# A change to a kernel

A Trainium2 kernel in raw Bass for eight cores. Each change is traced through the code before it is run; then its result is given, and at the end why.

## The inputs

From the reference program:

~~~python
kernel_name = 'mk_adaln_d1_jaxref_2048_6e315a'
~~~

The reference program's inputs, by name, type and shape, before any split over the cores:

~~~text
L0_attn_x: float32 [8, 2048, 2048]
L0_attn_Wq: float32 [2048, 2048]
L0_attn_Wk: float32 [2048, 2048]
L0_attn_Wv: float32 [2048, 2048]
L0_attn_Wo: float32 [2048, 2048]
L0_ffn_router_weight: float32 [8, 2048]
L0_ffn_gate_up_proj: float32 [8, 2816, 2048]
L0_ffn_down_proj: float32 [8, 2048, 1408]
L0_ffn_sh_gate_w: float32 [5632, 2048]
L0_ffn_sh_up_w: float32 [5632, 2048]
L0_ffn_sh_down_w: float32 [2048, 5632]
L0_ffn_shared_gate_w: float32 [1, 2048]
L0_c: float32 [8, 2048]
L0_wmod: float32 [2048, 12288]
~~~

## The kernel

This version passes the check below. Parts that the changes do not touch are left out, as marked.

~~~python
import contextlib
import numpy as np
import concourse.bass as bass
import concourse.mybir as mybir
from concourse.bass_utils import run_bass_kernel_spmd
F32 = mybir.dt.float32
F16 = mybir.dt.float16
I32 = mybir.dt.int32
I8 = mybir.dt.int8
AF = mybir.ActivationFunctionType
ALU = mybir.AluOpType
AX = mybir.AxisListType.X
KC = 16
S = 2048
D = 2048
EPS = 1e-5
DENOM = float(np.sqrt(np.float32(2048.0)) / np.float32(2048.0))
NE = 8
IM = 11
NQ = 4
NBANK = 8
RING_PANELS = ((3, 1), (3, 2))
RING_ATT = 5
RING_FFN = 7
NYST = 6
NPREV = 4
NFB = 14
NT = 16
SIZES = (4,) * 8 + (2,) * 4 + (1,) * 3
NSL = len(SIZES)
BASE = tuple(128 * sum(SIZES[:s]) for s in range(NSL))
ROWS = 128 * sum(SIZES)
NROWT = sum(SIZES)
MODC = {0: "sa", 1: "ca", 2: "ga", 3: "sb", 4: "cb", 5: "gb"}
MODF = (1, 2, 4, 5, 7, 8, 10, 11)
COLOF = {"sa": 0, "ca": 16, "sb": 32, "cb": 48}
SEMS = (
    "cons_in", "c_in", "cf_in", "smask_in", "rtsg_in", "siluc_ok", "silucb_ok",
    "group_done", "w_used", "mrow_ok", "modcol_ok", "gate_ok",
    "ln_stat", "ln_aggr", "rs_ok", "ln_rec", "xn_ok", "t1_ok", "hsc_ok",
    "k_ok", "kv_ok", "scan_ok", "vhat_ok", "wog_ok", "x1_ok", "t2_ok",
    "route", "sig_ok", "e2_ok", "gidx_ok",
    "sil_ok", "hid_ok", "ts_ok", "ssil_ok", "shid_ok", "y_ok", "yd_ok", "dw_in",
    "r_ok", "rsum_ok", "gated_ok", "base_ok", "ftmp_ok", "fin_ok", "eps_ok",
    "vv_ok", "mod_used",
)
def gate_or_up(q, n):
    return ("G", q, n // 2, "gu"[n % 2], (0, 1, 2, 3))
def program():
    p = []
    for q in range(8):
        p += [("LN", 2 * q), ("LN", 2 * q + 1), ("T1", q)]
        if q % 2 == 1:
            p += [("MOD", q // 2), ("COL", q // 2)]
    p += [("HSC",)]
    for f in range(16):
        for c in range(4):
            p += [("QKV", f, c)]
            if c == 0 and f - 1 in MODF and MODC[(4 + MODF.index(f - 1)) // 2] in COLOF:
                p += [("COL", 4 + MODF.index(f - 1))]
        if f in MODF:
            p += [("MOD", 4 + MODF.index(f))]
        if f >= 12:
            p += [("WOLD", 2 * (f - 12)), ("WOLD", 2 * (f - 12) + 1)]
    p += [("WOLD", n) for n in range(8, 16)]
    for t in range(4):
        p += [("WO", t, (0, 1))]
    for t in range(4):
        p += [("WO", t, (2, 3)), ("LN", 16 + t)]
    for t in range(4, 16):
        if t % 2 == 0:
            p += [("T2", t // 2 - 2)]
        p += [("WO", t, (0, 1, 2, 3)), ("LN", 16 + t)]
    p += [("T2", 6)]
    p += [("FFN",)]
# ... lines 76 to 90 left out
    for n, s in enumerate(order):
        nxt = order[n + 1] if n + 1 < NSL else None
        more = [("TS", nxt, t) for t in range(SIZES[nxt])] if nxt is not None else []
        for i in range(IM):
            slots += [("SG", s, i)]
            if i == 1 and nxt is not None:
                slots += [("GA", nxt, t) for t in range(min(2, SIZES[nxt]))]
        if nxt is not None:
            slots += more[:2]
        for pn in range(4):
            slots += [("SD", s, pn)]
            if pn == 0 and len(more) > 2:
                slots += [("GA", nxt, t) for t in range(2, len(more))]
            if pn == 2:
# ... lines 105 to 141 left out
def cover(steps):
    out = list(steps)
    for st in steps:
        if st[0] == "SG" and st[2] == 0:
            i = out.index(st)
            last = max((j for j in range(i) if out[j][0] == "TS" and out[j][1] == st[1]),
                       default=None)
            if last is not None and not any(x[0] in "GD" for x in out[last:i]):
                j = next((j for j in range(i, len(out)) if out[j][0] in "GD"), None)
                if j is not None:
                    out.insert(i, out.pop(j))
    return out
def spread(a, cost, b, time):
    suma, sumb = sum(map(cost, a)), sum(map(time, b))
    out, ia, done, at = [], 0, 0.0, 0.0
    for x in b:
        while ia < len(a) and done * sumb <= at * suma:
            done += cost(a[ia])
            out.append(a[ia])
            ia += 1
        out.append(x)
        at += time(x)
    return out + a[ia:]
def finals():
    return [(t, pn) for pn in range(4) for t in range(NT)]
# ... lines 167 to 169 left out
        self.place, self.turn, self.before = [], [], []
# ... lines 171 to 182 left out
                self.group(("mod", fs, 0), sem, by)
                self.group(("mod", fs, 1), sem, by)
# ... lines 185 to 252 left out
    def group(self, key, sem, by=1):
        self.count[sem] = self.count.get(sem, 0) + by
        self.g[key] = len(self.freed)
        self.freed.append((sem, self.count[sem]))
        self.last = len(self.freed)
    def use(self):
        self.wused += 1
        return "w_used", self.wused
    def weights(self, key, source, sem, value):
        n = self.load[key] = len(self.used)
        slot = self.next % self.ring
        self.next += 1
        self.place.append(slot)
        self.before.append(self.last_in.get(slot))
        self.turn.append(1 if self.before[n] is None else self.turn[self.before[n]] + 1)
        self.last_in[slot] = n
        self.used.append((sem, value))
        self.source.append(source)
R_COPY = 1
R_TOP = 17
R_RANK = R_TOP + 13
R_SLOT = 13
R_SLOTS = R_RANK + R_SLOT * NSL
R_TOK = R_SLOTS + 14
R_ALL = R_TOK + 4
def _build():
# ... lines 279 to 285 left out
    def dram(name, shape, dtype, kind="ExternalInput"):
        return nc.dram_tensor(name, shape, dtype, kind=kind).ap()
    X = dram("X", [S, D], F32)
    CC = dram("CC", [128, 16], F32)
    CONSTS = dram("CONSTS", [128, 384], F16)
    CF = dram("CF", [128, 42], F32)
    SMASK = dram("SMASK", [128, 128], F32)
    IOTA = dram("IOTA", [128, 144], F16)
    WQKV = dram("WQKV", [16, 3, 128, 2048], F32)
    WO = dram("WO", [16, 128, 2048], F32)
    WMOD = dram("WMOD", [12, 8, 128, 2048], F32)
    GUP = dram("GUP", [NE * 22 * 128, 2048], F32)
    DWA = dram("DWA", [NE * 8 * 128, 2048], F32)
    DWB = dram("DWB", [NE * 4 * 128, 1536], F32)
    SHGU = dram("SHGU", [88, 128, 2048], F32)
    SHD = dram("SHD", [4, 4, 128, 11, 512], F32)
    RTSG = dram("RTSG", [128, 144], F32)
    OUT = dram("OUT", [S, D], F32, "ExternalOutput")
    X1 = dram("X1", [S, D], F32, "Internal")
    H2N = dram("H2N", [S, D], F16, "Internal")
    Y = dram("Y", [ROWS, D], F16, "Internal")
    SH = dram("SH", [S, D], F16, "Internal")
    def sbuf(name, shape, dtype):
        return nc.alloc_sbuf_tensor(name, shape, dtype).ap()
    ra = sbuf("ra", [128, 104448], I8)
    rb = [sbuf("rb0", [128, 32768], I8), sbuf("rb1", [128, 32768], I8)]
    s1 = sbuf("s1", [128, 4096], I8)
    wring = sbuf("wring", [128, RING_FFN * 4096], I8)
    late = wring[:, RING_ATT * 4096:RING_FFN * 4096]
    gab = sbuf("gab", [128, 4096], I8)
    gb16 = sbuf("gb16", [128, 2048], F16)
    def carve(region, off, dtype, *shape):
        n = int(np.prod(shape)) * (2 if dtype == F16 else 4)
        ap = region[:, off:off + n].bitcast(dtype)
        if len(shape) == 2:
            ap = ap.rearrange("p (a b) -> p a b", b=shape[-1])
        if len(shape) == 3:
            ap = ap.rearrange("p (a b c) -> p a b c", b=shape[1], c=shape[2])
        return ap
    xt = [carve(rb[0], 8192 * i, F32, 2048) for i in range(4)]
    xn = [carve(late, 4096 * i, F16, 2048) for i in range(2)]
    silucb = carve(s1, 0, F16, KC, 128)
    mrow = carve(ra, 98304, F16, 1024)
    h1 = carve(ra, 0, F16, KC, 2048)
    kst = [carve(ra, 100352 + 1024 * i, F16, 512) for i in range(2)]
    kv = [carve(late, 2048 * i, F32, 512) for i in range(2)]
    kvt = [carve(late, 4096 + 2048 * i, F32, 512) for i in range(2)]
    mring = [carve(ra, 65536 + 4096 * i, F16, 2, 1024) for i in range(8)]
    vh = [carve(rb[i], 0, F16, KC, 1024) for i in range(2)]
    wo_t = [carve(ra, 65536, F16, KC, 512), carve(ra, 81920, F16, KC, 512),
            carve(ra, 0, F16, KC, 512), carve(ra, 16384, F16, KC, 512)]
    x1t = [carve(ra, 32768 + 8192 * i, F32, 2048) for i in range(4)]
    xn2 = [carve(late, 0, F16, 2048), carve(late, 4096, F16, 2048),
           carve(ra, 98304, F16, 2048), carve(s1, 0, F16, 2048)]
    ga16 = carve(gab, 0, F16, 2048)
    h2 = vh
    hid = carve(ra, 0, F16, IM, 2048)
    xg = carve(ra, 45056, F16, KC, 512)
    stag = [carve(ra, 61440 + 4096 * i, F16, 2048) for i in range(2)]
    hids = carve(ra, 69632, F16, IM, 512)
    yst = [carve(ra, 80896 + 1024 * i, F16, 512) for i in range(NYST)]
    sgt = [carve(ra, 87040 + 1024 * i, F16, 512) for i in range(4)]
    ssgt = [carve(ra, 91136 + 1024 * i, F16, 512) for i in range(2)]
    dw = carve(ra, 93184, F16, IM, 512)
    dr = [carve(wring, 12288 * i, F16, IM, 512) for i in range(2)]
    prev = [carve(s1, 1024 * i, F16, 512) for i in range(NPREV)]
    rt = ra[:, 69632:80896]
    lgt = carve(rt, 0, F32, NT, 9)
    rA = carve(rt, 1024, F32, NT, 8)
# ... lines 355 to 373 left out
    hif = carve(rt, 8576, F16, 2 * NT)
    ohl = carve(ra, 45056, F16, 2 * NT, 128)
    ohh = carve(ra, 53248, F16, 2 * NT, NROWT)
    idg = carve(gab, 0, I32, NSL, 22)
    ida = carve(gab, 1408, I32, NSL, 8)
# ... lines 379 to 384 left out
    rtsg = carve(gab, 2816, F16, 144)
    ya = [carve(ra, 45056 + 4096 * i, F16, 2048) for i in range(2)]
    yb = [carve(ra, 53248 + 4096 * i, F16, 2048) for i in range(2)]
    sht = [carve(ra, 61440 + 4096 * i, F16, 2048) for i in range(2)]
    x1h = [carve(ra, 69632 + 4096 * i, F32, 1024) for i in range(2)]
    gated = carve(s1, 0, F32, 1024)
    fbuf = [carve(ra, 45056 + 2048 * i, F32, 512) for i in range(NFB)]
    ftmp = [carve(ra, 45056 + 2048 * (NFB + i), F32, 512) for i in range(2)]
    cons = sbuf("cons", [128, 384], F16)
    ident, ones1, tri = cons[:, 0:128], cons[:, 128:256], cons[:, 256:384]
    cf = sbuf("cf", [128, 42], F32)
    idxw = cf[:, 0:8]
    bgu, bda, bdb = cf[:, 8:30], cf[:, 30:38], cf[:, 38:42]
    craw = sbuf("c_raw", [128, 16], F32)
    siluc = sbuf("silu_c", [128, 16], F16)
    modv = sbuf("modv", [128, 64], F32)
    stats = sbuf("stats", [128, 24], F32)
    mv = sbuf("mv", [128, 2], F32)
    rs = sbuf("rs", [128, 1], F32)
    rr = sbuf("rr", [128, 1], F32)
    eps = sbuf("eps", [128, 1], F32)
    ps = [stack.enter_context(nc.psum_tensor(f"ps{i}", [128, 512], F32)).ap()
          for i in range(NBANK)]
    sem = {n: stack.enter_context(nc.semaphore(n)) for n in SEMS}
    def sems(name, n):
        return [stack.enter_context(nc.semaphore(f"{name}{i}")) for i in range(n)]
    mod_in = sems("mod_in", 8)
    slot_in = sems("slot_in", RING_FFN)
    wo_in = sems("wo_in", 4)
    xt_in = sems("xt_in", 4)
    xr_in = sems("xr_in", 4)
    x1_sent = sems("x1_sent", 4)
    h2n_sent = sems("h2n_sent", 4)
    stag_in = sems("stag_in", 2)
    yst_sent = sems("yst_sent", NYST)
    dr_in = sems("dr_in", 2)
    prev_in = sems("prev_in", NPREV)
    yg_in = sems("yg_in", 2)
    sht_in = sems("sht_in", 2)
    x1h_in = sems("x1h_in", 2)
    base_sent = sems("base_sent", 2)
    fb_in = sems("fb_in", NFB)
    fb_sent = sems("fb_sent", NFB)
    def bank(key):
        return ps[pl.g[key] % NBANK]
    def bank16(key):
        return bank(key).bitcast(F16)
    def done(key):
        return pl.g[key] + 1
    def slot(n):
        s = pl.place[n]
        return wring[:, s * 4096:(s + 1) * 4096].bitcast(F16)
    def slot3(n, k, c):
        return slot(n)[:, 0:k * c].rearrange("p (k c) -> p k c", c=c)
    def vtile(t):
        return vh[t // 8], (t % 8) * 128
    LAST_QKV = done(("q", 15, 3))
    LAST_WO = done(("wo", 15, 3))
    LAST_SD = done(("sd", order[-1], 3, SIZES[order[-1]] - 1))
    LAST_TS = done(("ts", order[-1], SIZES[order[-1]] - 1, 1))
    N_Y = len(pl.y)
    def ysent(y):
        return yst_sent[y % NYST], 16 * (y // NYST + 1)
    def pe_program():
        pe = nc.tensor
        def wait_bank(key):
            g = pl.g[key]
            if g >= NBANK:
                name, value = pl.freed[g - NBANK]
                pe.wait_ge(sem[name], value)
        def wait_load(key):
            n = pl.load[key]
            pe.wait_ge(slot_in[pl.place[n]], 16 * pl.turn[n])
            return n
        def mod(fs):
            row = MODC[fs // 2] in COLOF
            a, b = bank(("mod", fs, 0)), bank(("mod", fs, 1))
            if row:
                a, b = a[0:1, :], b[0:1, :]
            else:
                pe.wait_ge(sem["silucb_ok"], 1)
            wait_bank(("mod", fs, 0))
            wait_bank(("mod", fs, 1))
            for kk in range(8):
                if fs < 4:
                    w = slot3(wait_load(("mod", fs, kk)), 2, 1024)
                else:
                    pe.wait_ge(mod_in[kk], 16 * (fs - 3))
                    w = mring[kk]
                for j in range(2):
                    k = 2 * kk + j
                    lhs = siluc[:, k:k + 1] if row else silucb[:, k, :]
                    ma = pe.matmul(a, lhs, w[:, j, 0:512], start=(k == 0), stop=(k == KC - 1))
                    mb = pe.matmul(b, lhs, w[:, j, 512:1024], start=(k == 0), stop=(k == KC - 1))
                if kk < 7:
                    mb.then_inc(sem["w_used" if fs < 4 else "mod_used"], 1)
            ma.then_inc(sem["group_done"], 1)
            mb.then_inc(sem["group_done"], 1)
        def col(fs):
            wait_bank(("col", fs))
            pe.wait_ge(sem["mrow_ok"], mrow_no[fs])
            for j in range(8):
                m = pe.matmul(bank(("col", fs))[:, j:j + 1], mrow[0:1, j * 128:(j + 1) * 128],
                              ones1[0:1, 0:1], start=True, stop=True)
            m.then_inc(sem["group_done"], 1)
        def t1(p):
            pe.wait_ge(sem["xn_ok"], 2 * p + 2)
            for b in range(4):
                wait_bank(("t1", p, b))
                for kk in range(4):
                    for j in range(2):
                        k = 4 * b + kk
                        m = pe.transpose(
                            bank16(("t1", p, b))[:, kk * 256 + j * 128:kk * 256 + (j + 1) * 128],
                            xn[j][:, k * 128:(k + 1) * 128], ident)
                m.then_inc(sem["group_done"], 1)
        def qkv(f, c):
            for w in "kvq":
                n = wait_load((w, f))
                wait_bank((w, f, c))
                for k in range(KC):
                    if f == 0 and c == 0 and w == "k":
                        pe.wait_ge(sem["hsc_ok"], k + 1)
                    m = pe.matmul(bank((w, f, c)), slot3(n, KC, 128)[:, k, :],
                                  h1[:, k, c * 512:(c + 1) * 512],
                                  start=(k == 0), stop=(k == KC - 1))
                m.then_inc(sem["group_done"], 1)
        def wo(t, pns):
            v, c0 = vtile(t)
            pe.wait_ge(sem["vhat_ok"], 64)
            for pn in pns:
                pe.wait_ge(wo_in[pn], 64)
                wait_bank(("wo", t, pn))
                for k in range(KC):
                    m = pe.matmul(bank(("wo", t, pn)), v[:, k, c0:c0 + 128], wo_t[pn][:, k, :],
                                  start=(k == 0), stop=(k == KC - 1))
                m.then_inc(sem["group_done"], 1)
        def t2(p):
            pe.wait_ge(sem["xn_ok"], 16 + 2 * p + 2)
            for b in range(4):
                wait_bank(("t2", p, b))
                for kk in range(4):
                    for j in range(2):
                        k = 4 * b + kk
                        m = pe.transpose(
                            bank16(("t2", p, b))[:, kk * 256 + j * 128:kk * 256 + (j + 1) * 128],
                            xn2[(2 * p + j) % 4][:, k * 128:(k + 1) * 128], ident)
                m.then_inc(sem["group_done"], 1)
        def router():
            pe.wait_ge(sem["t2_ok"], 128)
            pe.wait_ge(sem["rtsg_in"], 16)
            wait_bank("rt")
            for t in range(NT):
                v, c0 = vtile(t)
                for k in range(KC):
                    m = pe.matmul(bank("rt")[:, t * 16:t * 16 + 9], v[:, k, c0:c0 + 128],
                                  rtsg[:, k * 9:(k + 1) * 9], start=(k == 0),
                                  stop=(k == KC - 1))
            m.then_inc(sem["group_done"], 1)
        def prefix():
            wait_bank("pfx")
            pe.wait_ge(sem["route"], R_TOP)
            flat = rMh.rearrange("p a b -> p (a b)")
            pe.matmul(bank("pfx")[:, 0:128], tri, flat, start=True, stop=True)
            pe.matmul(bank("pfx")[:, 128:256], ones1, flat, start=True,
                      stop=True).then_inc(sem["group_done"], 1)
        def tokens():
            wait_bank("tk")
            pe.wait_ge(sem["route"], R_TOK)
            for j in range(2 * NT):
                m = pe.matmul(bank("tk")[:, 0:NROWT], ohl[:, j, :], ohh[:, j, :],
                              start=(j == 0), stop=(j == 2 * NT - 1))
            m.then_inc(sem["group_done"], 1)
        def gate_up(q, i, w, cs):
            n = wait_load((w, q, i))
            for c in cs:
                if q == 0 and i == 0:
                    pe.wait_ge(sem["t2_ok"], 32 * (c + 1))
                wait_bank((w, q, i, c))
                v = h2[c // 2]
                for k in range(KC):
                    m = pe.matmul(bank((w, q, i, c)), slot3(n, KC, 128)[:, k, :],
                                  v[:, k, (c % 2) * 512:(c % 2 + 1) * 512],
                                  start=(k == 0), stop=(k == KC - 1))
                m.then_inc(sem["group_done"], 1)
        def slot_tr(s, t):
            m = pl.tileno[s, t]
            pe.wait_ge(stag_in[m % 2], 16 * (m // 2 + 1))
            for b in range(2):
                wait_bank(("ts", s, t, b))
                for kk in range(8):
                    k = 8 * b + kk
                    x = pe.transpose(bank16(("ts", s, t, b))[:, kk * 128:(kk + 1) * 128],
                                     stag[m % 2][:, k * 128:(k + 1) * 128], ident)
                x.then_inc(sem["group_done"], 1)
        def slot_gate_up(s, i):
            wd = SIZES[s] * 128
            pe.wait_ge(sem["ts_ok"], KC * (pl.tileno[s, SIZES[s] - 1] + 1))
            for w in ("sg", "su"):
                n = wait_load((w, s, i))
                wait_bank((w, s, i))
                for k in range(KC):
                    m = pe.matmul(bank((w, s, i))[:, 0:wd], slot3(n, KC, 128)[:, k, :],
                                  xg[:, k, 0:wd], start=(k == 0), stop=(k == KC - 1))
                m.then_inc(sem["group_done"], 1)
        def slot_down(s, pn):
            pe.wait_ge(sem["shid_ok"], IM * (pl.slotno[s] + 1))
            n = [wait_load(("sd", s, pn, kg)) for kg in range(3)]
            for t in range(SIZES[s]):
                wait_bank(("sd", s, pn, t))
                for k in range(IM):
                    m = pe.matmul(bank(("sd", s, pn, t)), hids[:, k, t * 128:(t + 1) * 128],
                                  slot(n[k // 4])[:, (k % 4) * 512:(k % 4 + 1) * 512],
                                  start=(k == 0), stop=(k == IM - 1))
                m.then_inc(sem["group_done"], 1)
        def shared_down(q, pn):
# ... lines 601 to 604 left out
            else:
                w = dw
                pe.wait_ge(sem["dw_in"], 48 * (4 * q + pn + 1 - (2 if (q, pn) == (3, 3) else 0)))
            for t in range(NT):
                wait_bank(("d", q, pn, t))
# ... lines 610 to 612 left out
                m.then_inc(sem["group_done"], 1)
# ... lines 614 to 649 left out
    def act_program():
        act = nc.scalar
        nrow = [0]
        def ln(t):
            act.wait_ge(sem["ln_aggr"], t + 1)
            act.activation(rs, mv[:, 1:2], AF.Sqrt, bias=eps).then_inc(sem["rs_ok"], 1)
        def mod(fs):
            if MODC[fs // 2] not in COLOF:
                return
            if nrow[0]:
                act.wait_ge(sem["modcol_ok"], nrow[0])
            nrow[0] += 1
            for h in range(2):
                act.wait_ge(sem["group_done"], done(("mod", fs, h)))
                act.copy(mrow[0:1, h * 512:(h + 1) * 512],
                         bank(("mod", fs, h))[0:1, :]).then_inc(sem["mrow_ok"], 1)
        def t1(p):
            for b in range(4):
                act.wait_ge(sem["group_done"], done(("t1", p, b)))
                act.copy(h1[:, 4 * b:4 * b + 4, p * 256:(p + 1) * 256],
                         bank16(("t1", p, b)).rearrange("p (k c) -> p k c", c=256)).then_inc(
                             sem["t1_ok"], 1)
        def qkv(f, c):
            n = f * 4 + c
            act.wait_ge(sem["group_done"], done(("k", f, c)))
            if n >= 2:
                act.wait_ge(sem["kv_ok"], n - 1)
            act.copy(kst[n % 2], bank(("k", f, c))).then_inc(sem["k_ok"], 1)
        def t2(p):
            v, c0 = vh[p // 4], (p % 4) * 256
            act.wait_ge(sem["modcol_ok"], 8)
            for k in range(KC):
                b = k // 4
                if k % 4 == 0:
                    act.wait_ge(sem["group_done"], done(("t2", p, b)))
                act.activation(v[:, k, c0:c0 + 256],
                               bank16(("t2", p, b))[:, (k % 4) * 256:(k % 4 + 1) * 256],
                               AF.Identity,
                               bias=modv[:, COLOF["sb"] + k:COLOF["sb"] + k + 1],
                               scale=modv[:, COLOF["cb"] + k:COLOF["cb"] + k + 1]).then_inc(
                                   sem["t2_ok"], 1)
        def top():
            act.wait_ge(sem["route"], R_COPY)
            act.activation(sig, lgt[:, :, 8], AF.Sigmoid).then_inc(sem["sig_ok"], 1)
            act.wait_ge(sem["route"], 13)
            act.activation(v16[4], v16[3], AF.Exp).then_inc(sem["e2_ok"], 1)
        def gate(q, i, cs):
            for c in cs:
                n = (q * IM + i) * 4 + c
                act.wait_ge(sem["group_done"], done(("g", q, i, c)))
                if n >= 4:
                    act.wait_ge(sem["hid_ok"], n - 3)
                act.activation(sgt[c], bank(("g", q, i, c)), AF.Silu).then_inc(sem["sil_ok"], 1)
        def slot_gate_up(s, i):
            n = pl.slotno[s] * IM + i
            wd = SIZES[s] * 128
            act.wait_ge(sem["group_done"], done(("sg", s, i)))
            if n >= 2:
                act.wait_ge(sem["shid_ok"], n - 1)
            act.activation(ssgt[n % 2][:, 0:wd], bank(("sg", s, i))[:, 0:wd],
                           AF.Silu).then_inc(sem["ssil_ok"], 1)
        def wait_yst(y):
            if y >= NYST:
                act.wait_ge(*ysent(y - NYST))
        def slot_down(s, pn):
            for t in range(SIZES[s]):
                y = pl.y["sd", s, pn, t]
                act.wait_ge(sem["group_done"], done(("sd", s, pn, t)))
                wait_yst(y)
                act.copy(yst[y % NYST], bank(("sd", s, pn, t))).then_inc(sem["y_ok"], 1)
        def shared_down(pn):
            for t in range(NT):
                y = pl.y["d", 0, pn, t]
                act.wait_ge(sem["group_done"], done(("d", 0, pn, t)))
                wait_yst(y)
                act.activation(yst[y % NYST], bank(("d", 0, pn, t)), AF.Copy,
                               scale=sig[:, t:t + 1]).then_inc(sem["y_ok"], 1)
# ... lines 727 to 729 left out
        for st in prog:
            kind, a = st[0], st[1:]
            if kind == "LN":
                ln(*a)
            elif kind == "MOD":
                mod(*a)
            elif kind == "T1":
                t1(*a)
            elif kind == "QKV":
                qkv(*a)
            elif kind == "T2":
                t2(*a)
            elif kind == "R" and a[0] == "top":
                top()
            elif kind == "G" and a[2] == "g":
                gate(a[0], a[1], a[3])
            elif kind == "SG":
                slot_gate_up(*a)
            elif kind == "SD":
                slot_down(*a)
            elif kind == "D" and a[0] == 0:
                shared_down(a[1])
    def dve_program():
        dve = nc.vector
        rn = [0]
        gates = [0]
        nh = [0]
        def ln(t):
            src, n = (xt[t % 4], t) if t < 16 else (x1t[t % 4], t - 16)
            if t < 16:
                dve.wait_ge(xt_in[t % 4], 16 * (t // 4 + 1))
            else:
                dve.wait_ge(sem["x1_ok"], x1_no[n])
            if t:
                dve.wait_ge(sem["ln_aggr"], t)
            for j in range(4):
                m = dve.bn_stats(stats[:, 6 * j:6 * j + 6], src[:, 512 * j:512 * (j + 1)])
            m.then_inc(sem["ln_stat"], 1)
            dve.wait_ge(sem["ln_stat"], t + 1)
            if t:
                dve.wait_ge(sem["xn_ok"], t)
            dve.bn_aggr(mv, stats).then_inc(sem["ln_aggr"], 1)
            dve.wait_ge(sem["rs_ok"], t + 1)
            dve.reciprocal(rr, rs).then_inc(sem["ln_rec"], 1)
            dve.wait_ge(sem["ln_rec"], t + 1)
            if t < 16:
                dst = xn[t % 2]
                if t >= 2:
                    dve.wait_ge(sem["group_done"], done(("t1", t // 2 - 1, 3)))
            else:
                dst = xn2[n % 4]
                if n >= 4:
                    dve.wait_ge(sem["group_done"], done(("t2", n // 2 - 2, 3)))
                    dve.wait_ge(h2n_sent[n % 4], 16 * (n // 4))
            dve.tensor_scalar(dst, src, mv[:, 0:1], rr, op0=ALU.subtract,
                              op1=ALU.mult).then_inc(sem["xn_ok"], 1)
        def mod(fs):
            if MODC[fs // 2] in COLOF:
                return
            dst = ga16 if MODC[fs // 2] == "ga" else gb16
            for h in range(2):
                o = (fs % 2) * 1024 + h * 512
                g = dst[:, o:o + 512]
                b = bank(("mod", fs, h))
                dve.wait_ge(sem["group_done"], done(("mod", fs, h)))
                dve.tensor_scalar(g, b, 0.0, 2.0, op0=ALU.is_ge, op1=ALU.mult).then_inc(
                    sem["gate_ok"], 1)
                dve.wait_ge(sem["gate_ok"], gates[0] + 1)
                dve.scalar_tensor_tensor(b, g, -1.0, b, op0=ALU.add, op1=ALU.mult).then_inc(
                    sem["gate_ok"], 1)
                dve.wait_ge(sem["gate_ok"], gates[0] + 2)
                dve.tensor_single_scalar(b, b, 0.25, ALU.max).then_inc(sem["gate_ok"], 1)
                dve.wait_ge(sem["gate_ok"], gates[0] + 3)
                dve.scalar_tensor_tensor(g, g, -1.0, b, op0=ALU.add, op1=ALU.mult).then_inc(
                    sem["gate_ok"], 1)
                gates[0] += 4
        def col(fs):
            v = MODC[fs // 2]
            c0 = COLOF[v] + 8 * (fs % 2)
            dve.wait_ge(sem["group_done"], done(("col", fs)))
            dve.tensor_single_scalar(modv[:, c0:c0 + 8], bank(("col", fs))[:, 0:8],
                                     1.0 if v in ("ca", "cb") else 0.0, ALU.add).then_inc(
                                         sem["modcol_ok"], 1)
        def hscale():
            dve.wait_ge(sem["t1_ok"], 32)
            dve.wait_ge(sem["modcol_ok"], 4)
            for k in range(KC):
                dve.tensor_scalar(h1[:, k, :], h1[:, k, :],
                                  modv[:, COLOF["ca"] + k:COLOF["ca"] + k + 1],
                                  modv[:, COLOF["sa"] + k:COLOF["sa"] + k + 1],
                                  op0=ALU.mult, op1=ALU.add).then_inc(sem["hsc_ok"], 1)
        def qkv(f, c):
            n = f * 4 + c
            dve.wait_ge(sem["k_ok"], n + 1)
            dve.wait_ge(sem["group_done"], done(("v", f, c)))
            if n >= 2:
                dve.wait_ge(sem["scan_ok"], n - 1)
            dve.tensor_mul(kv[n % 2], kst[n % 2], bank(("v", f, c))).then_inc(sem["kv_ok"], 1)
            dve.wait_ge(sem["kv_ok"], n + 1)
            if n >= 2:
                dve.wait_ge(sem["vhat_ok"], n - 1)
            if n:
                dve.wait_ge(sem["scan_ok"], n)
            start = kvt[(n - 1) % 2][:, 511:512] if c else 0.0
            dve.tensor_tensor_scan(kvt[n % 2], kv[n % 2],
                                   ones1[:, 0:1].broadcast_to([128, 512]), start,
                                   op0=ALU.add, op1=ALU.mult).then_inc(sem["scan_ok"], 1)
            dve.wait_ge(sem["scan_ok"], n + 1)
            dve.wait_ge(sem["group_done"], done(("q", f, c)))
            dve.scalar_tensor_tensor(vh[c // 2][:, f, (c % 2) * 512:(c % 2 + 1) * 512],
                                     bank(("q", f, c)), DENOM, kvt[n % 2], op0=ALU.mult,
                                     op1=ALU.mult).then_inc(sem["vhat_ok"], 1)
        def wo(t, pns):
            for pn in pns:
# ... lines 844 to 846 left out
                dve.wait_ge(sem["group_done"], done(("wo", t, pn)))
# ... lines 848 to 850 left out
                dve.wait_ge(xr_in[t % 4], 16 * (t // 4 + 1))
                dve.tensor_tensor(x1t[t % 4][:, cols], b, x1t[t % 4][:, cols],
                                  op=ALU.add).then_inc(sem["x1_ok"], 1)
            x1_no[t] = nh[0]
        def seq(inst):
            inst.then_inc(sem["route"], 1)
            rn[0] += 1
            dve.wait_ge(sem["route"], rn[0])
        def wide(v):
            return v.unsqueeze(2).broadcast_to([128, NT, 8])
        def wide8(v):
            return v.unsqueeze(1).broadcast_to([128, NT, 8])
# ... lines 863 to 865 left out
            dve.wait_ge(sem["group_done"], done("rt"))
            dve.wait_ge(sem["group_done"], done(("t2", 7, 3)))
# ... lines 868 to 889 left out
            dve.wait_ge(sem["group_done"], done("pfx"))
# ... lines 891 to 932 left out
        def pos():
# ... lines 934 to 956 left out
            seq(dve.tensor_scalar(exs, exs, -1.0, 8.0, op0=ALU.mult, op1=ALU.add))
            def ids(dst, n, base):
                e = exs.unsqueeze(2).broadcast_to([128, NSL, n])
                b = base.unsqueeze(1).broadcast_to([128, NSL, n])
                seq(dve.scalar_tensor_tensor(dst, e, 128.0 * n, b, op0=ALU.mult, op1=ALU.add))
# ... lines 962 to 964 left out
        def slot_tokens():
            dve.wait_ge(sem["group_done"], done("tk"))
            dve.tensor_copy(gidx, bank("tk")[:, 0:NROWT]).then_inc(sem["gidx_ok"], 1)
        def gated_up(q, i, cs):
            if q == 0 and i == 8:
                for j in range(4):
                    dve.wait_ge(x1_sent[j], 64)
            for c in cs:
                n = (q * IM + i) * 4 + c
                dve.wait_ge(sem["sil_ok"], n + 1)
                dve.wait_ge(sem["group_done"], done(("u", q, i, c)))
                dve.tensor_mul(hid[:, i, c * 512:(c + 1) * 512], sgt[c],
                               bank(("u", q, i, c))).then_inc(sem["hid_ok"], 1)
        def slot_tr(s, t):
            for k in range(KC):
                if k % 8 == 0:
                    dve.wait_ge(sem["group_done"], done(("ts", s, t, k // 8)))
                dve.tensor_scalar(xg[:, k, t * 128:(t + 1) * 128],
                                  bank16(("ts", s, t, k // 8))[:, (k % 8) * 128:(k % 8 + 1) * 128],
                                  modv[:, COLOF["cb"] + k:COLOF["cb"] + k + 1],
                                  modv[:, COLOF["sb"] + k:COLOF["sb"] + k + 1],
                                  op0=ALU.mult, op1=ALU.add).then_inc(sem["ts_ok"], 1)
        def slot_gate_up(s, i):
            n = pl.slotno[s] * IM + i
            wd = SIZES[s] * 128
            dve.wait_ge(sem["ssil_ok"], n + 1)
            dve.wait_ge(sem["group_done"], done(("su", s, i)))
            dve.tensor_mul(hids[:, i, 0:wd], ssgt[n % 2][:, 0:wd],
                           bank(("su", s, i))[:, 0:wd]).then_inc(sem["shid_ok"], 1)
        def shared_more(q, pn):
            for t in range(NT):
                y = pl.y["d", q, pn, t]
                n = ((q - 1) * 4 + pn) * NT + t
                dve.wait_ge(sem["group_done"], done(("d", q, pn, t)))
                dve.wait_ge(prev_in[n % NPREV], 16 * (n // NPREV + 1))
                dve.wait_ge(*ysent(y - NYST))
                dve.scalar_tensor_tensor(yst[y % NYST], bank(("d", q, pn, t)), sig[:, t:t + 1],
                                         prev[n % NPREV], op0=ALU.mult, op1=ALU.add).then_inc(
                                             sem["yd_ok"], 1)
# ... lines 1004 to 1034 left out
                dve.wait_ge(sem["group_done"], done(("d", 3, pn, t)))
# ... lines 1036 to 1043 left out
        dve.memset(eps, EPS).then_inc(sem["eps_ok"], 1)
        dve.wait_ge(sem["siluc_ok"], 1)
        dve.tensor_copy(silucb, siluc.unsqueeze(2).broadcast_to([128, KC, 128])).then_inc(
            sem["silucb_ok"], 1)
        dve.wait_ge(sem["cons_in"], 16)
        dve.wait_ge(sem["cf_in"], 16)
        for st in prog:
            kind, a = st[0], st[1:]
            if kind == "LN":
                ln(*a)
            elif kind == "MOD":
                mod(*a)
            elif kind == "COL":
                col(*a)
            elif kind == "HSC":
                hscale()
            elif kind == "QKV":
                qkv(*a)
            elif kind == "WO":
                wo(*a)
            elif kind == "R":
                {"top": top, "rank": rank, "slot": greedy, "pos": pos}[a[0]](*a[1:])
            elif kind == "G" and a[2] == "u":
                gated_up(a[0], a[1], a[3])
            elif kind == "TK":
                slot_tokens()
            elif kind == "TS":
                slot_tr(*a)
            elif kind == "SG":
                slot_gate_up(*a)
            elif kind == "B":
                base(*a)
            elif kind == "D" and a[0] in (1, 2):
                shared_more(*a)
            elif kind == "D" and a[0] == 3:
                finish(a[1])
    def pool_program():
        gp = nc.gpsimd
        def column(ids):
            return bass.IndirectOffsetOnAxis(ap=ids, axis=0)
        def load(key):
# ... lines 1085 to 1088 left out
            elif pl.place[n] == RING_ATT:
                gp.wait_ge(sem["group_done"], done(("t2", 7, 3)))
                for i in range(4):
                    gp.wait_ge(h2n_sent[i], 64)
                gp.dma_start(rtsg, RTSG).then_inc(sem["rtsg_in"], 16)
            src = pl.source[n]
            what = src[0]
            dst = slot(n)
            into = slot_in[pl.place[n]]
            if what == "WMOD":
                gp.dma_start(dst, WMOD[src[1], src[2]]).then_inc(into, 16)
            elif what == "QKV":
                gp.dma_start(dst, WQKV[src[1], src[2]]).then_inc(into, 16)
            elif what == "SHGU":
                gp.dma_start(dst, SHGU[src[1]]).then_inc(into, 16)
            elif what == "GU":
                s, j = src[1:]
                gp.indirect_dma_start(dst, None, GUP, column(idg[:, s, j:j + 1]),
                                      bounds_check=gup_end,
                                      oob_is_err=False).then_inc(
                    into, 16)
            elif src[3] < 2:
                s, pn, kg = src[1:]
                gp.indirect_dma_start(dst, None, DWA,
                                      column(ida[:, s, 2 * pn + kg:2 * pn + kg + 1]),
                                      bounds_check=dwa_end, oob_is_err=False).then_inc(
# ... lines 1115 to 1121 left out
        def mod_load(fs, kk):
            if fs > 4 and kk < 7:
                gp.wait_ge(sem["mod_used"], 7 * (fs - 5) + kk + 1)
            elif fs > 4:
                gp.wait_ge(sem["group_done"], done(("mod", fs - 1, 1)))
            gp.dma_start(mring[kk], WMOD[fs, kk].rearrange(
                "p (j c) -> p j c", c=1024)).then_inc(mod_in[kk], 16)
        def wo_load(n):
            pn, kg = n // 4, n % 4
            if n == 0:
                gp.wait_ge(sem["group_done"], done(("mod", 11, 1)))
            if n == 8:
                gp.wait_ge(sem["group_done"], LAST_QKV)
            gp.dma_start(wo_t[pn][:, 4 * kg:4 * kg + 4, :],
                         WO[n].rearrange("p (k c) -> p k c", c=512)).then_inc(wo_in[pn], 16)
        def gather(s, t):
            m = pl.tileno[s, t]
            row = BASE[s] // 128 + t
            if m == 0:
                gp.wait_ge(sem["route"], R_ALL)
                gp.wait_ge(sem["gidx_ok"], 1)
                for j in range(4):
                    gp.wait_ge(x1_sent[j], 64)
            if m >= 2:
                gp.wait_ge(sem["group_done"], done(("ts", *tiles[m - 2], 1)))
            gp.indirect_dma_start(stag[m % 2], None, H2N, column(gidx[:, row:row + 1])).then_inc(
                stag_in[m % 2], 16)
        def down_load(q, pn):
            if (q, pn) in RING_PANELS:
                dst, into = dr[pn - 1], dr_in[pn - 1]
                gp.wait_ge(sem["group_done"], done(("u", 3, IM - 1, 3)))
            else:
                dst, into = dw, sem["dw_in"]
                if (q, pn) == (3, 3):
                    gp.wait_ge(sem["group_done"], done(("d", 3, 0, NT - 1)))
                elif q or pn:
                    gp.wait_ge(sem["group_done"], done(("d", q - (pn == 0), (pn - 1) % 4, NT - 1)))
            for k0, k1 in ((0, 4), (4, 8), (8, IM)):
                gp.dma_start(dst[:, k0:k1, :], SHD[q, pn][:, k0:k1, :]).then_inc(into, 16)
        def y_gather(t):
            if t == 0:
                gp.wait_ge(sem["group_done"], LAST_SD)
                for y in range(N_Y - NYST, N_Y):
                    gp.wait_ge(*ysent(y))
            if t >= 2:
                gp.wait_ge(sem["rsum_ok"], t - 1)
            gp.indirect_dma_start(ya[t % 2], None, Y, column(posi[:, 0, t:t + 1])).then_inc(
                yg_in[t % 2], 16)
            gp.indirect_dma_start(yb[t % 2], None, Y, column(posi[:, 1, t:t + 1])).then_inc(
                yg_in[t % 2], 16)
# ... lines 1172 to 1175 left out
        for st in prog:
            kind, a = st[0], st[1:]
            if kind == "MOD":
                for kk in range(8):
                    if a[0] < 4:
                        load(("mod", a[0], kk))
                    else:
                        mod_load(a[0], kk)
            elif kind == "QKV":
                if a[1] == 0:
                    for w in "kvq":
# ... lines 1187 to 1192 left out
            elif kind == "GA":
                gather(*a)
            elif kind == "SG":
                load(("sg", *a))
                load(("su", *a))
            elif kind == "SD":
                for kg in range(3):
                    load(("sd", *a, kg))
            elif kind == "DL":
                down_load(*a)
            elif kind == "B":
                y_gather(*a)
    def sp_program():
        sp = nc.sync
        def x_load(t):
            if t >= 4:
                sp.wait_ge(sem["xn_ok"], t - 3)
            sp.dma_start(xt[t % 4], X[t * 128:(t + 1) * 128, :]).then_inc(xt_in[t % 4], 16)
        def x_again(t):
            if t >= 4:
                sp.wait_ge(x1_sent[t % 4], 16 * (t // 4))
                sp.wait_ge(sem["xn_ok"], 16 + t - 3)
            sp.dma_start(x1t[t % 4], X[t * 128:(t + 1) * 128, :]).then_inc(xr_in[t % 4], 16)
        def ln2_out(t):
            sp.wait_ge(sem["x1_ok"], 8 + 2 * (t + 1) if t < 4 else 16 + 4 * (t - 3))
            sp.dma_start(X1[t * 128:(t + 1) * 128, :], x1t[t % 4]).then_inc(x1_sent[t % 4], 16)
            sp.wait_ge(sem["xn_ok"], 16 + t + 1)
            sp.dma_start(H2N[t * 128:(t + 1) * 128, :], xn2[t % 4]).then_inc(h2n_sent[t % 4], 16)
            if t + 4 < 16:
                x_again(t + 4)
        ny = {"y_ok": 0, "yd_ok": 0}
        def y_store(y, dst, name):
            ny[name] += 1
            sp.wait_ge(sem[name], ny[name])
            sp.dma_start(dst, yst[y % NYST]).then_inc(yst_sent[y % NYST], 16)
        def prev_load(q, pn, t):
            n = ((q - 1) * 4 + pn) * NT + t
            if n == 0:
                sp.wait_ge(sem["t2_ok"], 128)
                sp.wait_ge(h2n_sent[3], 64)
            if n >= NPREV:
                sp.wait_ge(sem["yd_ok"], n - NPREV + 1)
            sp.wait_ge(*ysent(pl.y["d", q - 1, pn, t]))
            sp.dma_start(prev[n % NPREV],
                         SH[t * 128:(t + 1) * 128, pn * 512:(pn + 1) * 512]).then_inc(
                             prev_in[n % NPREV], 16)
        def x1_half(n):
            t, h = n // 2, n % 2
            if n >= 2:
                sp.wait_ge(base_sent[n % 2], 16 * (n // 2))
            sp.dma_start(x1h[n % 2], X1[t * 128:(t + 1) * 128,
                                        h * 1024:(h + 1) * 1024]).then_inc(x1h_in[n % 2], 16)
        def sh_load(t):
            if t >= 2:
                sp.wait_ge(sem["gated_ok"], 2 * t - 2)
            sp.dma_start(sht[t % 2], SH[t * 128:(t + 1) * 128, :]).then_inc(sht_in[t % 2], 16)
        def base(t):
            if t == 0:
                sp.wait_ge(sem["group_done"], LAST_SD)
# ... lines 1252 to 1266 left out
        def f_load(e):
            t, pn = fin[e]
            if e == 0:
                for i in range(2):
                    sp.wait_ge(base_sent[i], 16 * NT)
            if e >= NFB:
                sp.wait_ge(fb_sent[e % NFB], 16 * (e // NFB))
            sp.dma_start(fbuf[e % NFB],
                         X1[t * 128:(t + 1) * 128, pn * 512:(pn + 1) * 512]).then_inc(
                             fb_in[e % NFB], 16)
        def f_store(e):
            t, pn = fin[e]
            sp.wait_ge(sem["fin_ok"], e + 1)
            sp.dma_start(OUT[t * 128:(t + 1) * 128, pn * 512:(pn + 1) * 512],
                         fbuf[e % NFB]).then_inc(fb_sent[e % NFB], 16)
# ... lines 1282 to 1286 left out
        sp.wait_ge(sem["group_done"], LAST_QKV)
# ... lines 1288 to 1294 left out
                sp.wait_ge(sem["group_done"], done(("t2", 7, 3)))
# ... lines 1296 to 1332 left out
_NC_CACHE = []
def _get_nc():
    if not _NC_CACHE:
        _NC_CACHE.append(_build())
    return _NC_CACHE[0]
def _prep_inputs(ins):
# ... lines 1339 to 1343 left out
    def panels(w):
        n = w.shape[0] // 128
        return w.T.reshape(16, 128, n, 128).transpose(2, 1, 0, 3).reshape(n, 128, 2048)
    p = np.arange(128, dtype=np.float32)[:, None]
    cf = np.concatenate([
        np.tile(8.0 - np.arange(8, dtype=np.float32), (128, 1)),
# ... lines 1350 to 1360 left out
    shared = {
# ... lines 1362 to 1365 left out
        "SMASK": np.tile((np.arange(128) % 16 != 0).astype(np.float32), (128, 1)),
        "IOTA": np.concatenate(
            [np.tile(np.arange(128), (128, 1)),
# ... lines 1369 to 1390 left out
def kernel(**ins):
    in_maps = _prep_inputs(ins)
    nc = _get_nc()
    res = run_bass_kernel_spmd(nc, in_maps, core_ids=list(range(8)))
    outs = [np.asarray(res.results[b]["OUT"]) for b in range(8)]
    return np.ascontiguousarray(np.stack(outs)).astype(np.float32)
~~~

## The check

Each version is built for the chip and then run in the instruction-level simulator with its race detector on. The run must end, and the outputs must be finite and agree with the reference within bounds. A version can fail by a data race, a semaphore race, a deadlock, NaN or inf, wrong values, a read of memory that it has not written, or a refusal by the build. The simulator fills memory that was never written with NaN and refuses most reads of bytes that still belong to an earlier tile.

## Change 1, to the kernel above

~~~diff
--- before.py
+++ after.py
@@ -48,12 +48,17 @@
     return ("G", q, n // 2, "gu"[n % 2], (0, 1, 2, 3))
 def program():
     p = []
-    for q in range(8):
-        p += [("LN", 2 * q), ("LN", 2 * q + 1), ("T1", q)]
-        if q % 2 == 1:
-            p += [("MOD", q // 2), ("COL", q // 2)]
-    p += [("HSC",)]
-    for f in range(16):
+    for q in range(2):
+        for t in (4 * q, 4 * q + 2):
+            p += [("LN", t), ("LN", t + 1), ("T1", t // 2)]
+        p += [("MOD", q), ("COL", q)]
+    for fs in (2, 3):
+        p += [("MOD", fs), ("COL", fs)]
+    p += [("HSC", 0), ("HSC", 1)] + [("LN", t) for t in range(8, 12)]
+    p += [("QKV", 0, 0), ("QKV", 0, 1), ("T1", 4), ("T1", 5), ("HSC", 2)]
+    p += [("LN", t) for t in range(12, 16)]
+    p += [("QKV", 0, 2), ("T1", 6), ("T1", 7), ("HSC", 3), ("QKV", 0, 3)]
+    for f in range(1, 16):
         for c in range(4):
             p += [("QKV", f, c)]
             if c == 0 and f - 1 in MODF and MODC[(4 + MODF.index(f - 1)) // 2] in COLOF:
@@ -322,8 +327,10 @@
         if len(shape) == 3:
             ap = ap.rearrange("p (a b c) -> p a b c", b=shape[1], c=shape[2])
         return ap
-    xt = [carve(rb[0], 8192 * i, F32, 2048) for i in range(4)]
-    xn = [carve(late, 4096 * i, F16, 2048) for i in range(2)]
+    xt = ([carve(rb[0], 8192 * i, F32, 2048) for i in range(1, 4)]
+          + [carve(rb[1], 8192 * i, F32, 2048) for i in range(1, 3)])
+    xn = ([carve(ra, 90112 + 4096 * i, F16, 2048) for i in range(2)]
+          + [carve(rb[1], 24576 + 4096 * i, F16, 2048) for i in range(2)])
     silucb = carve(s1, 0, F16, KC, 128)
     mrow = carve(ra, 98304, F16, 1024)
     h1 = carve(ra, 0, F16, KC, 2048)
@@ -411,7 +418,7 @@
     mod_in = sems("mod_in", 8)
     slot_in = sems("slot_in", RING_FFN)
     wo_in = sems("wo_in", 4)
-    xt_in = sems("xt_in", 4)
+    xt_in = sems("xt_in", 5)
     xr_in = sems("xr_in", 4)
     x1_sent = sems("x1_sent", 4)
     h2n_sent = sems("h2n_sent", 4)
@@ -496,15 +503,15 @@
                         k = 4 * b + kk
                         m = pe.transpose(
                             bank16(("t1", p, b))[:, kk * 256 + j * 128:kk * 256 + (j + 1) * 128],
-                            xn[j][:, k * 128:(k + 1) * 128], ident)
+                            xn[(2 * p + j) % 4][:, k * 128:(k + 1) * 128], ident)
                 m.then_inc(sem["group_done"], 1)
         def qkv(f, c):
             for w in "kvq":
                 n = wait_load((w, f))
                 wait_bank((w, f, c))
                 for k in range(KC):
-                    if f == 0 and c == 0 and w == "k":
-                        pe.wait_ge(sem["hsc_ok"], k + 1)
+                    if f == 0 and w == "k":
+                        pe.wait_ge(sem["hsc_ok"], KC * c + k + 1)
                     m = pe.matmul(bank((w, f, c)), slot3(n, KC, 128)[:, k, :],
                                   h1[:, k, c * 512:(c + 1) * 512],
                                   start=(k == 0), stop=(k == KC - 1))
@@ -755,9 +762,9 @@
         gates = [0]
         nh = [0]
         def ln(t):
-            src, n = (xt[t % 4], t) if t < 16 else (x1t[t % 4], t - 16)
+            src, n = (xt[t % 5], t) if t < 16 else (x1t[t % 4], t - 16)
             if t < 16:
-                dve.wait_ge(xt_in[t % 4], 16 * (t // 4 + 1))
+                dve.wait_ge(xt_in[t % 5], 16 * (t // 5 + 1))
             else:
                 dve.wait_ge(sem["x1_ok"], x1_no[n])
             if t:
@@ -773,9 +780,9 @@
             dve.reciprocal(rr, rs).then_inc(sem["ln_rec"], 1)
             dve.wait_ge(sem["ln_rec"], t + 1)
             if t < 16:
-                dst = xn[t % 2]
-                if t >= 2:
-                    dve.wait_ge(sem["group_done"], done(("t1", t // 2 - 1, 3)))
+                dst = xn[t % 4]
+                if t >= 4:
+                    dve.wait_ge(sem["group_done"], done(("t1", t // 2 - 2, 3)))
             else:
                 dst = xn2[n % 4]
                 if n >= 4:
@@ -810,12 +817,12 @@
             dve.tensor_single_scalar(modv[:, c0:c0 + 8], bank(("col", fs))[:, 0:8],
                                      1.0 if v in ("ca", "cb") else 0.0, ALU.add).then_inc(
                                          sem["modcol_ok"], 1)
-        def hscale():
-            dve.wait_ge(sem["t1_ok"], 32)
+        def hscale(c):
+            dve.wait_ge(sem["t1_ok"], 8 * (c + 1))
             dve.wait_ge(sem["modcol_ok"], 4)
             for k in range(KC):
-                dve.tensor_scalar(h1[:, k, :], h1[:, k, :],
-                                  modv[:, COLOF["ca"] + k:COLOF["ca"] + k + 1],
+                part = h1[:, k, c * 512:(c + 1) * 512]
+                dve.tensor_scalar(part, part, modv[:, COLOF["ca"] + k:COLOF["ca"] + k + 1],
                                   modv[:, COLOF["sa"] + k:COLOF["sa"] + k + 1],
                                   op0=ALU.mult, op1=ALU.add).then_inc(sem["hsc_ok"], 1)
         def qkv(f, c):
@@ -1056,7 +1063,7 @@
             elif kind == "COL":
                 col(*a)
             elif kind == "HSC":
-                hscale()
+                hscale(*a)
             elif kind == "QKV":
                 qkv(*a)
             elif kind == "WO":
@@ -1205,9 +1212,11 @@
     def sp_program():
         sp = nc.sync
         def x_load(t):
-            if t >= 4:
-                sp.wait_ge(sem["xn_ok"], t - 3)
-            sp.dma_start(xt[t % 4], X[t * 128:(t + 1) * 128, :]).then_inc(xt_in[t % 4], 16)
+            if t >= 5:
+                sp.wait_ge(sem["xn_ok"], t - 4)
+            if t == 8:
+                sp.wait_ge(sem["group_done"], done(("mod", 2, 1)))
+            sp.dma_start(xt[t % 5], X[t * 128:(t + 1) * 128, :]).then_inc(xt_in[t % 5], 16)
         def x_again(t):
             if t >= 4:
                 sp.wait_ge(x1_sent[t % 4], 16 * (t // 4))
~~~

### Trace

1. Hunks in order.
 - `program()`: reorders LN, T1, MOD, COL; splits `("HSC",)` into four; interleaves QKV f=0 with LN 8..15 and T1 4..7; the main loop starts at f=1.
 - `xt`: 5 buffers, rb0 8192..32768 and rb1 8192..24576. `xn`: 4 buffers, ra 90112..98304 and rb1 24576..32768.
 - `xt_in`: 5 semaphores.
 - PE `t1`: `xn[(2 * p + j) % 4]`.
 - PE `qkv`: waits `hsc_ok` at `KC * c + k + 1` for every c of f=0.
 - DVE `ln`: modulus 5 for `xt`, modulus 4 for `xn`, wait on T1 `t // 2 - 2`.
 - `hscale(c)`: 512 columns, `t1_ok` at 8(c+1); dispatch passes `*a`.
 - SP `x_load`: `xn_ok` at t-4, plus a `group_done` wait at t=8.

2. Program coverage. q=0 gives LN 0,1,T1 0, LN 2,3,T1 1, MOD 0, COL 0. q=1 gives LN 4,5,T1 2, LN 6,7,T1 3, MOD 1, COL 1. Then come MOD 2, COL 2, MOD 3, COL 3, HSC 0, HSC 1, LN 8..11, QKV(0,0), QKV(0,1), T1 4, T1 5, HSC 2, LN 12..15, QKV(0,2), T1 6, T1 7, HSC 3, QKV(0,3). LN order is 0..15, which the `t + 1` counts of `ln_stat`, `ln_aggr` and `xn_ok` need. QKV n runs 0,1,2,3 in order. Skipping f=0 in the loop loses no MOD or COL, since 0 is not in `MODF` and neither is -1. The planner's walk in `__init__` is partly left out; the printed engines dispatch from one `prog`.

3. Do five `xt` slots recycle safely? t=5 writes `xt[0]` after `xn_ok` >= 1, which the `tensor_scalar` of LN 0 raises on completion. The earlier `bn_stats` of that tile finished before `ln_stat`. t=10 waits for 6, so LN 5 is done; t=15 waits for 11, so LN 10 is done. Semaphore: slot 0 gets t=0,5,10,15 and waits 16,32,48,64; slot 3 gets 3,8,13 and waits 16,32,48. Each slot has one DMA in flight, so no increment from another DMA can fill a count. Slot reuse is ordered by `sp.wait_ge(sem["xn_ok"], t - 4)`.

4. Do four `xn` slots recycle safely? LN 4 and LN 5 write `xn[0]`, `xn[1]` after done(("t1",0,3)); T1 0 read exactly those. LN 10 writes `xn[2]` after T1 3, which read (6+j)%4 = 2,3. LN 15 writes `xn[3]` after T1 5, which read 2,3. T1 7 reads (14+j)%4 = 2,3, written by LN 14 and 15, and waits `xn_ok` >= 16. Writer and reader agree on names.

5. Does an `xn` buffer collide in `ra`? 90112 = 65536 + 6*4096, so `xn[0]` and `xn[1]` are exactly `mring[6]` and `mring[7]`. The end, 98304, is where `mrow` starts, so there is no overlap there. `mod_load(4, kk)` has no wait of its own: both branches need `fs > 4`. What precedes it on the Pool queue? MOD 4 comes after QKV f=1, whose k, v, q loads are issued at c=0. Weight loads number 32 for MOD 0..3, then 32,33,34 for f=0 and 35,36,37 for f=1. With the five-slot ring (slots 5 and 6 are `late`, holding `kv` and `kvt`), load 37 takes slot 2, last filled by load 32, the k weights of f=0.

6. Following that: load 37 must not overwrite the k weights before their last use, the k group of QKV(0,3). The wait itself sits in the left-out lines of `load`, but that ring reuse is unchanged and the plan records a release per load. The k group of (0,3) waits `hsc_ok` >= 49..64, which HSC 3 raises after `t1_ok` >= 32, which ACT raises after T1 7. All readers of `xn` are then finished. Pool issues MOD 4 after load 37's wait, so the `mring` DMAs come after.

7. Collisions in rb0 and rb1. `vh` row f is 2048 bytes at 2048*f in each region. QKV f=0 writes 0..2048 while LN 12..15 still use `xt`, which now begins at 8192 in both regions. Row 4 is the first at 8192, written at QKV(4,·), after LN 0..15 on DVE and after HSC 3's wait for `t1_ok` >= 32, which follows T1 7's wait for `xn_ok` >= 16. `xn[2]`, `xn[3]` at rb1 24576 meet only rows 12..15. Their last reader, T1 7, precedes every later q group that DVE awaits. The old `xn` in `late` would have met `kv`; the new one leaves `late` to `kv` and `kvt`.

8. Split scaling. T1 p writes h1 columns 256p..256p+255, so block c is p=2c, 2c+1, and eight ACT increments per block give `t1_ok` 8,16,24,32. HSC 2 waits 24, with T1 0..5 issued before it. The scale needs `modcol_ok` 4: sa is fs 0,1 and ca is fs 2,3, all placed before HSC 0. `hsc_ok` rises 16 per block; QKV(0,2) k waits 33..48. The v and q matmuls follow k on PE, so they are covered. Concurrent ACT and DVE writes to columns 1024 on touch other bytes than the PE reads of c=0,1. In and out of `part` are the same pattern, so the partial-overlap hazard the Trainium skill gives for the 2-port mode, where input and output are offset, is absent.

9. Deadlock through order? DVE runs HSC 0, HSC 1, LN 8..11, QKV(0,0), QKV(0,1), HSC 2. LN 8 needs T1 2 done and x_load(8); that waits done(("mod",2,1)). MOD 2 on PE follows T1 0..3 and COL 1 and needs `xn_ok` only up to 8, so no cycle arises. Could SP still owe CC or CONSTS behind it? The DVE preamble waits `siluc_ok`, `cons_in`, `cf_in` before any LN; the old x_load(4) needed `xn_ok` 1, so those loads were never behind x_load(4). `sp_program`'s loop is left out.

10. Banks. Number QKV(0,0) and (0,1) groups 0..5, T1 4 6..9, T1 5 10..13, QKV(0,2) 14..16, T1 6 17..20, T1 7 21..24, QKV(0,3) from 25. Group 13 waits for release of 5, q(0,1), which DVE does before HSC 2. Group 14 waits for 6, copied by ACT in T1 4. Group 22 waits for 14, k(0,2), copied by ACT before its T1 6. LN 12 waits T1 4, issued on PE ahead of QKV(0,2). Every wait points backwards in one shared order.

11. `mrow` with consecutive MODs: ACT MOD 3 waits `modcol_ok` 3, raised after COL 2 has read the row. MOD 2 waits for 2 likewise. `kst` and `kvt` are untouched by the interposed LN, and the scan carry for n=2 still reads `kvt[1]` from n=1.

12. Weighing. No fault was met in buffers, counts or order. The riskiest new access is `xn[0:2]` under `mring[6:8]` with an unguarded first `mod_load`; it closes on load 37's reuse of load 32's slot together with `pe.wait_ge(sem["hsc_ok"], KC * c + k + 1)`. What remains is in left-out lines of `load` and `sp_program`. The forecast is a pass.

Verdict before the run: it passes the check (chance of passing: 87 in 100).

### Result

The version passed the check. It also gave the right result on a Trainium2 chip.

## Why change 1 passed

A near version failed with a data race:

~~~text
RaceCondition: Single-core race (core 0)
WRITE(wring) without proper synchronization with prior op READ(wring) which is PE instruction #385, but this WRITE is only synchronized with PE instructions through #320.
Prior Instruction I-535 :  PE Matmult out=[dt.float16@ps2_set:[[1024, 128], [1, 128]]] in=[dt.float16@cons_set:[[384, 128], [1, 128]], dt.float16@wring_set+10240:[[14336, 128], [1, 128]]] start_tensor_calc=True stop_tensor_calc=True is_transpose=True tile_size=(128, 128) tile_position=(0, 0) 
[cut]
~~~

From that version to this one:

~~~diff
--- before.py
+++ after.py
@@ -330,5 +330,5 @@
     xt = ([carve(rb[0], 8192 * i, F32, 2048) for i in range(1, 4)]
           + [carve(rb[1], 8192 * i, F32, 2048) for i in range(1, 3)])
-    xn = ([carve(late, 4096 * i, F16, 2048) for i in range(2)]
+    xn = ([carve(ra, 90112 + 4096 * i, F16, 2048) for i in range(2)]
           + [carve(rb[1], 24576 + 4096 * i, F16, 2048) for i in range(2)])
     silucb = carve(s1, 0, F16, KC, 128)
~~~

It could most easily have broken in the first two `xn` buffers. LN 8 to 11 now precede `("QKV", 0, 0)`, and T1 4 follows `("QKV", 0, 1)`, so `xn[0]` must survive two QKV blocks. Those blocks write `kv` and `kvt`, both carved from `late`. The line that keeps it right is `carve(ra, 90112 + 4096 * i, F16, 2048)`.

The near version kept `xn[0:2]` in `late`. The message reads f16 offset 10240, byte 20480, which is `RING_ATT * 4096`, the start of `late`. Counting PE matmuls and transposes: T1 0 to 3 give 128, four MOD/COL pairs 40 each, 288 in all. The k and v groups of (0,0) end at 304 and 320, and QKV(0,1) ends at 384. So #385 is T1 4's first transpose of `xn[0]`. A write ordered only through #320 is likely the `tensor_mul` into `kv[0]`, which waits `done(("v", f, c))`; the printed part of the message does not name the writer.

In the kernel before the change every T1 came before HSC, and QKV(0,0) waited on `hsc_ok`, so `late` could serve both. The deciding rule, from code and message: a write must be ordered with every read of the same bytes.

The trace in hindsight. Step 7 decided it: "The old `xn` in `late` would have met `kv`" is the near version's fault, and this version does not have it. Steps 3, 4, 8, 10 and 11 recount correctly.

Steps 5 and 6 rest on left-out lines: the wait in `load` and the five-slot ring in `__init__`. Step 9 infers the early SP loads from waits that are printed. Steps 2 and 10 assume that the planner follows `prog`. The result settles these doubts for this build: no race on `mring`, no deadlock. The separate chip run gave the right result.

To carry over. When a reorder makes a producer run ahead of code that used to follow its consumer, list every buffer carved from the same bytes and check that none is written between the early write and its delayed read.
